# A change to a kernel

A Trainium2 kernel in raw Bass for eight cores. Each change is traced through the code before it is run; then its result is given, and at the end why.

## The inputs

From the reference program:

~~~python
kernel_name = 'mk_decoder_postln_d1_seqx_r8_474e57'
~~~

The reference program's inputs, by name, type and shape, before any split over the cores:

~~~text
x: float32 [8, 128, 512]
ctx_4096: float32 [8, 128, 512]
L0_attn_Wq: float32 [512, 512]
L0_attn_Wk: float32 [512, 128]
L0_attn_Wv: float32 [512, 128]
L0_attn_Wo: float32 [512, 512]
L0_xattn_Wq: float32 [512, 4096]
L0_xattn_Wk: float32 [512, 512]
L0_xattn_Wv: float32 [512, 512]
L0_xattn_Wo: float32 [4096, 512]
L0_ffn_gate_w: float32 [8, 512]
L0_ffn_base_w: float32 [512, 512]
L0_ffn_base_b: float32 [512]
L0_ffn_lora_A: float32 [8, 16, 512]
L0_ffn_lora_B: float32 [8, 512, 16]
~~~

## The kernel

This version passes the check below. Parts that the changes do not touch are left out, as marked.

~~~python
from contextlib import ExitStack
import numpy as np
import concourse.bass as bass
from concourse import mybir
F32 = mybir.dt.float32
F32R = mybir.dt.float32r
BF16 = mybir.dt.bfloat16
U32 = mybir.dt.uint32
ALU = mybir.AluOpType
ACT = mybir.ActivationFunctionType
AX_X = mybir.AxisListType.X
NCORES = 8
P = 128
B, T, D = 8, 128, 512
C = D // P
H, KV, HD = 32, 8, 16
GS = H // KV
HALF = HD // 2
KD = KV * HD
SLOT = 4 * HD
PAIRS = H // 2
NS = KV
QUAD = 2 * HD
XH, XG, XD = 32, 4, 128
HB = 4
QBLOCKS = XH // HB
BLOCK_G = XH // XG // HB
NU = XH // 2
XSCALE = float(XD) ** -0.5
KEYS = 2 * T
E, R, TOPK = 8, 16, 2
ER = E * R
SCALING = 2.0
EPS = 1e-5
MASKED = -1e30
C_COS, C_SIN, C_NSIN, C_IOTA = 0, HD, HD + HALF, HD + 2 * HALF
C_N = C_IOTA + E
XK, XV = 0, 1
def q_block(b):
    return 2 + b if b < 2 else 2 * b + 1
def o_block(b):
    return 4 + 2 * b if b < QBLOCKS - 1 else 2 + 2 * QBLOCKS - 1
BASE = 2 + 2 * QBLOCKS
LORA = BASE + 1
NW = LORA + 1
AG = ER + E
RAWS, SPLITS = 4, 6
EARLY = 4
def decoder(nc, x, xt_in, context, sa_wq, sa_wkv, sa_wo, stream, lora, base_b, table, out):
    with ExitStack() as ctx:
        def sbuf(name, shape, dt=F32, scope=ctx):
            return scope.enter_context(nc.sbuf_tensor(name, shape, dt))
        def sem(name):
            return ctx.enter_context(nc.semaphore(name))
        bank = [ctx.enter_context(nc.psum_tensor(f"bank{i}", [P, 512], F32)) for i in range(8)]
# ... lines 56 to 86 left out
        xt = sbuf("xt", [P, C, T], F32, sa)
        rot1 = sbuf("rot1", [P, 3, H // 2, HD], F32, sa)
        rot2 = sbuf("rot2", [P, 3, H // 2, HD], F32, sa)
        qpad = sbuf("qpad", [P, H, SLOT], F32R, sa)
        kpad = sbuf("kpad", [P, KV, 2, SLOT], F32R, sa)
        qt = sbuf("qt", [P, PAIRS, T], F32R, sa)
        kt = sbuf("kt", [P, KV, 2, T], F32R, sa)
        vpad = sbuf("vpad", [P, KV, 3 * HD], F32, sa)
        onepad = sbuf("onepad", [P, 3 * HD], F32, sa)
        smax = sbuf("smax", [P, 3, GS], F32, sa)
        share_of = sbuf("share_of", [P, 2, T], F32, sa)
# ... lines 98 to 111 left out
        xptl = sbuf("xptl", [P, 2, 2, 2 * T], F32R, xa)
        xoh = sbuf("xoh", [P, 2, 2 * T], F32R, xa)
        xol = sbuf("xol", [P, 2, 2 * T], F32R, xa)
        xmax = sbuf("xmax", [P, 2, 2], F32, xa)
        xsum = sbuf("xsum", [P, 2, 2, 2], F32, xa)
        bias = sbuf("bias", [1, D], F32, xa)
        lw = sbuf("lw", [P, T], F32, xa)
        x2t = sbuf("x2t", [P, C, T], F32, xa)
        wlow = sbuf("wlow", [P, ER], F32, xa)
        top = sbuf("top", [P, 8], F32, xa)
        topi = sbuf("topi", [P, 8], U32, xa)
        topf = sbuf("topf", [P, TOPK], F32, xa)
        share = sbuf("share", [P, 4], F32, xa)
        gates = sbuf("gates", [P, TOPK + 1, E], F32, xa)
        xa.close()
        made, consts_in, x_in, wo_in, cx_in = (
            sem(n) for n in ("made", "consts_in", "x_in", "wo_in", "cx_in"))
        wkv_in = [sem(f"wkv_in{half}") for half in range(2)]
        wq_in = [sem(f"wq_in{part}") for part in range(4)]
        raw_in = [sem(f"raw_in{s}") for s in range(RAWS)]
        first_keys_in = sem("first_keys_in")
        bias_in, stored = sem("bias_in"), sem("stored")
        w_hi, w_hi_dve, w_split = sem("w_hi"), sem("w_hi_dve"), sem("w_split")
        xt_landed, kv_ready, q_ready = sem("xt_landed"), sem("kv_ready"), sem("q_ready")
        kt_zeroed = sem("kt_zeroed")
        roped_k, roped_q, v_copied = sem("roped_k"), sem("roped_q"), sem("v_copied")
        kt_ready, kt_copied, qt_ready, qt_copied = (sem(n) for n in ("kt_ready", "kt_copied", "qt_ready", "qt_copied"))
        s_ready, max_set, exp_done = (sem(n) for n in ("s_ready", "max_set", "exp_done"))
        pt_ready, pt_copied, sum_ready, at_ready = (sem(n) for n in ("pt_ready", "pt_copied", "sum_ready", "at_ready"))
        at_copied, proj_ready = sem("at_copied"), sem("proj_ready")
        cx_hi, cx_split = sem("cx_hi"), sem("cx_split")
        x1_ready, x1t_ready, x1_hi, x1_split = (sem(n) for n in ("x1_ready", "x1t_ready", "x1_hi", "x1_split"))
        k_done, k_copied, kx_ready, k_hi, k_split = (sem(n) for n in ("k_done", "k_copied", "kx_ready", "k_hi", "k_split"))
        v_done, v_hi, v_split = sem("v_done"), sem("v_hi"), sem("v_split")
        xq_done, xq_copied, xqt_ready, xq_hi, xq_split = (
            sem(n) for n in ("xq_done", "xq_copied", "xqt_ready", "xq_hi", "xq_split"))
        xs_done, xmax_set, xexp_done, xp_normed = (sem(n) for n in ("xs_done", "xmax_set", "xexp_done", "xp_normed"))
        xpt_ready, xpt_hi, xpt_split = sem("xpt_ready"), sem("xpt_hi"), sem("xpt_split")
        xo_ready, xo_split, xout_done = sem("xo_ready"), sem("xo_split"), sem("xout_done")
        x2_ready, x2t_ready = sem("x2_ready"), sem("x2t_ready")
        x2t_copied = [sem(f"x2t_copied{a}") for a in range(2)]
        base_skip = sem("base_skip")
        ag_ready, top_set, top_exp, wlow_set = (sem(n) for n in ("ag_ready", "top_set", "top_exp", "wlow_set"))
        lw_ready, lw_copied, ff_ready, out_set = (sem(n) for n in ("lw_ready", "lw_copied", "ff_ready", "out_set"))
        var_ready, sd_ready, ff_done, left_set = (sem(n) for n in ("var_ready", "sd_ready", "ff_done", "left_set"))
        dve_chain = sem("dve_chain")
        block = ctx.enter_context(nc.Block())
        QB, KVB, QTB, KTB = (bank[0], bank[4]), bank[1], (bank[3], bank[7], bank[7], bank[5]), (bank[5], bank[6])
        SC, SUM, AT, WO_ACC = bank[0:3], bank[5], bank[6], bank[7]
        KB, VB, KXB, X1B = (bank[4], bank[0]), bank[1], bank[2], bank[3:5]
        XS, XPT, XO, XQT, XQ, XY = bank[0:2], bank[2:4], bank[4], bank[5], bank[6], bank[7]
        WARM_START, WARM_NORM = 10, 6
        X2B, FFB, AGB, LWB, IDLE = bank[0:2], bank[2:4], bank[4], bank[5], bank[6]
        def PT(w):
            return bank[3] if w == 0 or w % 2 else bank[4]
        def chunked(ap):
            return ap[:, :].rearrange("p (c n) -> p c n", c=C)
        def flat(ap):
            return ap.rearrange("p a b -> p (a b)")
        def raw_count(n):
            return 16 * (n // RAWS + 1)
        HALVES = [slice(a * (D // 2), (a + 1) * (D // 2)) for a in range(2)]
        def piece(tile, n, j):
            return tile[n % len(tile)][:, j, :]
        def base_rows(c):
            return raw[BASE % RAWS][:, c, :]
        def lora_rows():
            return flat(raw[LORA % RAWS][:])[:, 0:D]
        def gate_rows(c):
            return flat(raw[LORA % RAWS][:])[:, D + c * AG:D + (c + 1) * AG]
        PIECES = [(n, j) for n in range(BASE) for j in range(C)]
        DVE_PIECES = [(XK, 0), (XK, 1)] + [(XV, j) for j in range(C)]
        ACT_PIECES = [piece for piece in PIECES if piece not in DVE_PIECES]
        def piece_no(n, j):
            return n * C + j + 1
        def HIGH_SET(n, j):
            if (n, j) in DVE_PIECES:
                return w_hi_dve, DVE_PIECES.index((n, j)) + 1
            return w_hi, ACT_PIECES.index((n, j)) + 1
        @block.sync
        def _(sp):
            sp.dma_start(xt[:], xt_in).then_inc(xt_landed, 16)
            for half in range(2):
                chunks = slice(half * C // 2, (half + 1) * C // 2)
                sp.dma_start(wkv[:, chunks, :], sa_wkv[:, chunks, :]).then_inc(wkv_in[half], 16)
            sp.dma_start(consts[:], table).then_inc(consts_in, 16)
            for a in range(2):
                for half in range(2):
                    chunks = slice(half * C // 2, (half + 1) * C // 2)
                    sp.dma_start(wq[:, a, chunks, :], sa_wq[a, :, chunks, :]).then_inc(wq_in[2 * a + half], 16)
            sp.dma_start(cx_raw[:], context).then_inc(cx_in, 16)
            sp.dma_start(xin[:], x).then_inc(x_in, 16)
# ... lines 204 to 222 left out
        def _(pool):
# ... lines 224 to 231 left out
            pool.tensor_copy(identb[:], ident[:]).then_inc(made, 1)
            pool.memset(kpad[:, :, :, 3 * HD:].bitcast(F32), 0.0).then_inc(made, 1)
            pool.memset(qpad[:, :, 3 * HD:].bitcast(F32), 0.0).then_inc(made, 1)
            for side in (0, 2):
                pool.memset(vpad[:, :, side * HD:(side + 1) * HD], 0.0).then_inc(made, 1)
            for part in range(3):
                pool.memset(onepad[:, part * HD:(part + 1) * HD], float(part == 1)).then_inc(made, 1)
            pool.memset(ones[:], 1.0).then_inc(made, 1)
            pool.memset(eps[:], EPS).then_inc(made, 1)
# ... lines 241 to 249 left out
        def _(pe):
            def transpose_blocks(dst, srcs):
                for j, s in enumerate(srcs):
                    last = pe.transpose(dst[:, j * P:(j + 1) * P], s, ident[:])
                return last
            def passes(lh, ll, rh, rl):
                return [(ll, rh), (lh, rl), (lh, rh)]
            def run(o, ops, first=True, last=True):
                for i, (l, r) in enumerate(ops):
                    mm = pe.matmul(o, l, r, start=(first and i == 0), stop=(last and i == len(ops) - 1),
                                   skip_group_check=True)
                return mm
            def times_block(sh, sl, n, chunks=range(C)):
                ops = []
                for c in chunks:
                    ops += passes(sh[:, c, :], sl[:, c, :], wh[n % SPLITS][:, c, :], wl[n % SPLITS][:, c, :])
                return ops
            def warm_up(n, unread_bank=bank[4]):
                column, row = (nc.const_aps.tensor(1.0, [P, width], BF16) for width in (1, 512))
                for _ in range(n):
                    pe.matmul(unread_bank[0:1, :], column, row, start=True, stop=True)
            def project_kv():
                pe.wait_ge(xt_landed, 16)
                for c in range(C):
                    if c % (C // 2) == 0:
                        pe.wait_ge(wkv_in[c // (C // 2)], 16)
                    mm = pe.matmul(KVB[:, 0:2 * KD], xt[:, c, :], wkv[:, c, :], start=(c == 0), stop=(c == C - 1))
                mm.then_inc(kv_ready, 1)
            def project_q(a, half):
                pe.wait_ge(wq_in[2 * a + half], 16)
                for c in range(half * C // 2, (half + 1) * C // 2):
                    mm = pe.matmul(QB[a][:, 0:D // 2], xt[:, c, :], wq[:, a, c, :],
                                   start=(c == 0), stop=(c == C - 1), skip_group_check=True)
                if half == 1:
                    mm.then_inc(q_ready, 1)
            def add_x():
                pe.wait_ge(x_in, 16)
                pe.wait_ge(qt_copied, 3)
                pe.matmul(WO_ACC[:], ident[:], xin[:], start=True, stop=False, skip_group_check=True)
            def transpose_k(half):
                if half == 0:
                    pe.wait_ge(roped_k, 1)
                transpose_blocks(KTB[half], [flat(kpad[:, g]).bitcast(F32) for g in range(4 * half, 4 * half + 4)])\
                    .then_inc(kt_ready, 1)
            def transpose_q(part):
                pe.wait_ge(roped_q, part // 2 + 1)
                if part == 2:
                    pe.wait_ge(qt_copied, 2)
                if part == 3:
                    pe.wait_ge(kt_copied, 2)
                transpose_blocks(QTB[part], [flat(qpad[:, 2 * j:2 * j + 2, :]).bitcast(F32)
                                             for j in range(4 * part, 4 * part + 4)]).then_inc(qt_ready, 1)
            def scores(w):
                if w % 2 == 0:
                    pe.wait_ge(qt_copied, w // 2 + 1)
                if w % 4 == 0:
                    pe.wait_ge(kt_copied, 2 * (w // 4 + 1))
                if w == 1:
                    pe.wait_ge(v_copied, 1)
                if w >= 3:
                    pe.wait_ge(exp_done, w - 2)
                pe.matmul(SC[w % 3][:], identb[:], maskb[:].unsqueeze(1).to_broadcast([P, GS, T]),
                          start=True, stop=False, skip_group_check=True)
                for j in range(2):
                    mm = pe.matmul(SC[w % 3][:, 2 * j * T:2 * (j + 1) * T], qt[:, 2 * w + j, :], flat(kt[:, w]),
                                   start=False, stop=(j == 1), skip_group_check=True)
                mm.then_inc(s_ready, 1)
            def transpose_probs(w):
                pe.wait_ge(exp_done, w + 1)
                if w == 0:
                    pe.wait_ge(qt_copied, 1)
                elif w == 2:
                    pe.wait_ge(roped_q, 2)
                else:
                    pe.wait_ge(pt_copied, max(w - 1, 1))
                transpose_blocks(PT(w), [probs[:, w % 2, j, :] for j in range(GS)]).then_inc(pt_ready, 1)
            def by_quadrant(o, c, stationary):
                for e in range(2):
                    for quad in range(4):
                        w, i = 2 * c + quad // 2, 2 * (quad % 2) + e
                        mm = pe.matmul(o[quad * QUAD:(quad + 1) * QUAD, 0:T], stationary(w, (1 - e) * HD),
                                       pt[:, w % 4, i, :], start=(e == 0), stop=(e == 1), skip_group_check=True)
                return mm
            def weigh_values(c):
                pe.wait_ge(pt_copied, 2 * c + 2)
                if c == 0:
                    pe.wait_ge(qt_copied, 4)
                    pe.wait_ge(kt_copied, 4)
                    pe.wait_ge(made, 12)
                else:
                    pe.wait_ge(at_copied, c)
                by_quadrant(SUM, c, lambda w, o: onepad[:, o:o + QUAD]).then_inc(sum_ready, 1)
                by_quadrant(AT, c, lambda w, o: vpad[:, w, o:o + QUAD]).then_inc(at_ready, 1)
            def project_out(c):
                pe.wait_ge(at_copied, c + 1)
                if c == 0:
                    pe.wait_ge(wo_in, 16)
                mm = pe.matmul(WO_ACC[:], attn_t[:, c, :], wo[:, c, :], start=False, stop=(c == C - 1),
                               skip_group_check=True)
                if c == C - 1:
                    mm.then_inc(proj_ready, 1)
            def project_keys(src, chunks=range(C)):
                for c in chunks:
                    if src == 0:
                        if c == 0:
                            pe.wait_ge(pt_copied, NS - 1)
                        pe.wait_ge(cx_split, 1)
                        pe.wait_ge(w_split, piece_no(XK, c))
                    else:
                        pe.wait_ge(x1_split, 2)
                    mm = run(KB[src][:], times_block(*((cxh, cxl), (xth, xtl))[src], XK, (c,)), c == 0, c == C - 1)
                    if c == C - 1:
                        mm.then_inc(k_done, 1)
            def project_values(src, chunks=range(C)):
                for c in chunks:
                    if src == 0:
                        pe.wait_ge(exp_done, NS)
                        pe.wait_ge(w_split, piece_no(XV, c))
                    elif c == 0:
                        pe.wait_ge(v_split, 1)
                    mm = run(VB[:], times_block(*((cxh, cxl), (xth, xtl))[src], XV, (c,)), c == 0, c == C - 1)
                    if c == C - 1:
                        mm.then_inc(v_done, 1)
            def transpose_keys(src):
                pe.wait_ge(k_copied, src + 1)
                if src == 1:
                    pe.wait_ge(k_split, 1)
                transpose_blocks(KXB, [kraw[:, g * XD:(g + 1) * XD] for g in range(XG)]).then_inc(kx_ready, 1)
            def transpose_x1():
                for a in range(2):
                    pe.wait_ge(x1_ready, a + 1)
                    transpose_blocks(X1B[a], [x1[:, c * P:(c + 1) * P] for c in (2 * a, 2 * a + 1)]).then_inc(x1t_ready, 1)
            def project_queries(b, halves=(0, 1)):
                n = q_block(b)
                for half in halves:
                    pe.wait_ge(w_split, piece_no(n, 2 * half + 1))
                    if half == 0:
                        if b == 0:
                            pe.wait_ge(x1_split, 2)
                            pe.wait_ge(at_copied, C)
                        else:
                            pe.wait_ge(xq_copied, b)
                    mm = run(XQ[:], times_block(xth, xtl, n, range(2 * half, 2 * half + 2)), half == 0, half == 1)
                    if half == 1:
                        mm.then_inc(xq_done, 1)
            def transpose_queries(b):
                pe.wait_ge(xq_copied, b + 1)
                if b >= 1:
                    pe.wait_ge(xq_split, b)
                transpose_blocks(XQT, [qraw[:, j * XD:(j + 1) * XD] for j in range(HB)]).then_inc(xqt_ready, 1)
# ... lines 400 to 414 left out
            def cross_transpose(u):
                pe.wait_ge(xp_normed, u + 1)
                if u >= 2:
                    pe.wait_ge(xpt_split, u - 1)
                transpose_blocks(XPT[u % 2], [xp[:, u % 2, j, s * T:(s + 1) * T] for s in range(2) for j in range(2)])\
                    .then_inc(xpt_ready, 1)
            def cross_values(u):
                g = u // 2 // BLOCK_G
                pe.wait_ge(xpt_split, u + 1)
                if u >= 1:
                    pe.wait_ge(xo_split, u)
                ops = []
                for s in range(2):
                    ops += passes(vh[:, s, g, :], vl[:, s, g, :], xpth[:, u % 2, s, :], xptl[:, u % 2, s, :])
                run(XO[:, 0:2 * T], ops).then_inc(xo_ready, 1)
            def cross_out(u):
                n = o_block(u // 2)
                pe.wait_ge(xo_split, u + 1)
                if u % 2 == 0:
                    pe.wait_ge(w_split, piece_no(n, C - 1))
                ops = []
                for j in range(2):
                    cols, h = slice(j * T, (j + 1) * T), 2 * (u % 2) + j
                    ops += passes(xoh[:, u % 2, cols], xol[:, u % 2, cols],
                                  wh[n % SPLITS][:, h, :], wl[n % SPLITS][:, h, :])
                run(XY[:], ops, u == 0, u == NU - 1).then_inc(xout_done, 1)
# ... lines 441 to 445 left out
            transpose_k(0)
            transpose_k(1)
            project_q(1, 0)
            transpose_q(0)
            project_q(1, 1)
            scores(0)
            transpose_q(1)
            scores(1)
            scores(2)
            transpose_probs(0)
            scores(3)
            transpose_probs(1)
            transpose_q(2)
            transpose_q(3)
            scores(4)
            add_x()
            transpose_probs(2)
            scores(5)
            weigh_values(0)
            transpose_probs(3)
            scores(6)
            transpose_probs(4)
            scores(7)
            weigh_values(1)
            transpose_probs(5)
            project_out(0)
            transpose_probs(6)
            weigh_values(2)
            project_out(1)
            transpose_probs(7)
            project_keys(0, (0, 1))
            weigh_values(3)
            project_out(2)
            project_keys(0, (2, 3))
            project_out(3)
            project_values(0, range(C - 1))
            transpose_keys(0)
            project_values(0, (C - 1,))
            transpose_x1()
            project_keys(1)
            project_queries(0)
            transpose_keys(1)
            project_values(1, (0,))
            transpose_queries(0)
            project_values(1, (1, 2, 3))
            cross_scores(0)
            project_queries(1)
            cross_scores(1)
            for u in range(NU):
                b = u // 2 + 2
                if u == 0:
                    cross_transpose(0)
                if u % 2 == 0 and b - 1 < QBLOCKS:
                    transpose_queries(b - 1)
                if 1 <= u < NU - 1:
                    cross_scores(u + 1)
                if u >= 1:
# ... lines 503 to 538 left out
        def _(act):
            pieces = iter(ACT_PIECES)
            def copy(o, i, scale=1.0):
                return act.activation(o, i, ACT.Copy, scale=scale)
            def weights_high(count):
                for _ in range(count):
                    n, j = next(pieces, (None, None))
                    if n is None:
                        return
                    if j == 0 or n == XK:
                        act.wait_ge(raw_in[n % RAWS], raw_count(n))
                        if n == EARLY:
                            act.wait_ge(proj_ready, 1)
                        if n >= SPLITS:
                            act.wait_ge(*LAST_USE(n - SPLITS))
                    copy(piece(wh, n, j), piece(raw, n, j)).then_inc(w_hi, 1)
            def LAST_USE(n):
                if n == XK:
                    return k_done, 2
                if n == XV:
                    return v_done, 2
                for b in range(QBLOCKS):
                    if n == q_block(b):
                        return xq_done, b + 1
                    if n == o_block(b):
                        return xout_done, 2 * b + 2
            def exponentials(g):
                act.wait_ge(max_set, g + 1)
                if g >= 2:
                    act.wait_ge(pt_ready, g - 1)
                for i in range(GS):
                    last = act.activation(probs[:, g % 2, i, :], SC[g % 3][:, i * T:(i + 1) * T], ACT.Exp,
                                          bias=smax[:, g % 3, i:i + 1])
                last.then_inc(exp_done, 1)
            def keys_in_blocks(half):
                act.wait_ge(kt_ready, half + 1)
                for u in range(2):
                    rows = slice(u * SLOT, (u + 1) * SLOT)
                    copy(kt[rows, 4 * half:4 * half + 4, u, :],
                         KTB[half][rows, :].rearrange("p (g t) -> p g t", g=4)).then_inc(kt_copied, 1)
            def queries_scaled(part):
                act.wait_ge(qt_ready, part + 1)
                copy(qt[:, 4 * part:4 * part + 4, :], chunked(QTB[part]), HD ** -0.5).then_inc(qt_copied, 1)
            def probs_copy(g):
                act.wait_ge(pt_ready, g + 1)
                if g >= 4:
                    act.wait_ge(at_ready, g // 2 - 1)
                copy(pt[:, g % 4], chunked(PT(g))).then_inc(pt_copied, 1)
            def keys_copy(src):
                act.wait_ge(k_done, src + 1)
                if src == 1:
                    act.wait_ge(kx_ready, 1)
                copy(kraw[:], KB[src][:]).then_inc(k_copied, 1)
            def keys_high(src):
                act.wait_ge(kx_ready, src + 1)
                copy(kh[:, :, src * T:(src + 1) * T], chunked(KXB)).then_inc(k_hi, 1)
            def values_high(src):
                act.wait_ge(v_done, src + 1)
                copy(vh[:, src], chunked(VB)).then_inc(v_hi, 1)
            def queries_copy(b):
                act.wait_ge(xq_done, b + 1)
                if b >= 1:
                    act.wait_ge(xqt_ready, b)
                copy(qraw[:], XQ[:], XSCALE).then_inc(xq_copied, 1)
            def queries_high(b):
                act.wait_ge(xqt_ready, b + 1)
                if b >= 2:
                    act.wait_ge(xs_done, 2 * (b - 1))
                copy(xqh[:, b % 2], chunked(XQT)).then_inc(xq_hi, 1)
            def cross_exp(u):
                act.wait_ge(xmax_set, u + 1)
                for j in range(2):
                    s = XS[u % 2][:, j * KEYS:(j + 1) * KEYS]
                    last = act.activation(s, s, ACT.Exp, bias=xmax[:, u % 2, j:j + 1],
                                          accum_out=xsum[:, u % 2, 0, j:j + 1])
                last.then_inc(xexp_done, 1)
            def cross_pt_high(u):
                act.wait_ge(xpt_ready, u + 1)
                if u >= 2:
                    act.wait_ge(xo_ready, u - 1)
                copy(xpth[:, u % 2], XPT[u % 2][:, :].rearrange("p (s n) -> p s n", s=2)).then_inc(xpt_hi, 1)
            brought = iter(range(6))
            def bring_table(function):
                i = next(brought)
                act.activation(unread[:, i:i + 1], eps[:], function)
            def deviation(k):
                act.wait_ge(var_ready, k + 1)
                act.activation(rms[:, k, 0:1], meanvar[:, k, 1:2], ACT.Sqrt, bias=eps[:]).then_inc(sd_ready, 1)
            def rows_high(banks, ready, done):
                for a in range(2):
                    act.wait_ge(ready, a + 1)
                    copy(xth[:, 2 * a:2 * a + 2, :], banks[a][:, 0:2 * T].rearrange("p (c n) -> p c n", c=2)).then_inc(done, 1)
            act.wait_ge(made, 14)
            bring_table(ACT.Exp)
            act.wait_ge(kt_zeroed, 2)
            keys_in_blocks(0)
            act.wait_ge(roped_k, 1)
            copy(vpad[:, :, HD:2 * HD], KVB[:, KD:2 * KD].rearrange("p (g d) -> p g d", g=KV)).then_inc(v_copied, 1)
            keys_in_blocks(1)
            queries_scaled(0)
            queries_scaled(1)
            exponentials(0)
            exponentials(1)
            probs_copy(0)
            exponentials(2)
            probs_copy(1)
            queries_scaled(2)
            queries_scaled(3)
            exponentials(3)
            act.wait_ge(cx_in, 16)
            copy(cxh[:], cx_raw[:]).then_inc(cx_hi, 1)
            probs_copy(2)
            exponentials(4)
            weights_high(2)
            probs_copy(3)
            exponentials(5)
            probs_copy(4)
            exponentials(6)
            probs_copy(5)
            exponentials(7)
            probs_copy(6)
            probs_copy(7)
            bring_table(ACT.Sqrt)
            keys_copy(0)
            weights_high(4)
            deviation(0)
            weights_high(2)
            rows_high(X1B, x1t_ready, x1_hi)
            bring_table(ACT.Exp)
            weights_high(2)
            values_high(0)
            keys_high(0)
            keys_copy(1)
            weights_high(4)
            queries_copy(0)
            keys_high(1)
            queries_high(0)
            values_high(1)
            weights_high(1)
            cross_exp(0)
            weights_high(2)
            queries_copy(1)
            weights_high(1)
            for u in range(NU):
                b = u // 2 + 2
                if u == 0:
                    cross_pt_high(0)
                if u % 2 == 0 and b - 1 < QBLOCKS:
                    queries_high(b - 1)
                if u >= 1:
                    cross_pt_high(u)
                if u + 1 < NU:
                    cross_exp(u + 1)
                if u % 2 == 1 and b < QBLOCKS:
                    queries_copy(b)
                weights_high(2)
                weights_high(2)
            bring_table(ACT.Sqrt)
            deviation(1)
            bring_table(ACT.Exp)
            act.wait_ge(x2t_ready, 2)
            copy(x2t[:, 2:4, :], X2B[1][:, 0:2 * T].rearrange("p (c n) -> p c n", c=2)).then_inc(x2t_copied[1], 1)
            act.wait_ge(top_set, 1)
            act.activation(share[:, 1:2], share[:, 0:1], ACT.Exp).then_inc(top_exp, 1)
            bring_table(ACT.Sqrt)
            act.wait_ge(lw_ready, 1)
            copy(lw[:], LWB[:, 0:T]).then_inc(lw_copied, 1)
            deviation(2)
            act.wait_ge(ff_done, 1)
            act.activation(y[:, HALVES[1]], FFB[1][:, 0:D // 2], ACT.Identity, bias=shift[:], scale=rms[:, 2, 1:2])\
                .then_inc(out_set, 1)
            act.wait_ge(out_set, 1)
            act.dma_start(out[:, HALVES[1]], y[:, HALVES[1]]).then_inc(stored, 16)
        @block.vector
        def _(dve):
            chain = [0]
            def link(ins):
                chain[0] += 1
                ins.then_inc(dve_chain, 1)
                dve.wait_ge(dve_chain, chain[0])
            def low(o, whole, high):
                return dve.tensor_tensor(o, whole, high.bitcast(F32), ALU.subtract)
            def rotate(src, heads, part):
                v = src.rearrange("p (h d) -> p h d", h=heads)
                r1, r2 = rot1[:, part, 0:heads, :], rot2[:, part, 0:heads, :]
                cos = consts[:, C_COS:C_COS + HD].unsqueeze(1).to_broadcast([P, heads, HD])
                nsin = consts[:, C_NSIN:C_NSIN + HALF].unsqueeze(1).to_broadcast([P, heads, HALF])
                sin = consts[:, C_SIN:C_SIN + HALF].unsqueeze(1).to_broadcast([P, heads, HALF])
                dve.tensor_tensor(r1, v, cos, ALU.mult)
                dve.tensor_tensor(r2[:, :, 0:HALF], v[:, :, HALF:], nsin, ALU.mult)
                link(dve.tensor_tensor(r2[:, :, HALF:], v[:, :, 0:HALF], sin, ALU.mult))
                link(dve.tensor_tensor(r1, r1, r2, ALU.add))
                return r1
            def rope_k():
                whole = rotate(KVB[:, 0:KD], KV, 2)
                for u in range(2):
                    last = dve.tensor_copy(kpad[:, :, u, 0:2 * HD].rearrange("p g (two d) -> p g two d", two=2),
                                           whole.unsqueeze(2).to_broadcast([P, KV, 2, HD]))
                link(last)
                low(kpad[:, :, :, 2 * HD:3 * HD], whole.unsqueeze(2).to_broadcast([P, KV, 2, HD]), kpad[:, :, :, 0:HD])\
                    .then_inc(roped_k, 1)
            def rotate_q(a):
                dve.wait_ge(q_ready, a + 1)
                return rotate(QB[a][:, 0:D // 2], H // 2, a)
            def split_q(a, whole):
                o = qpad[:, a * H // 2:(a + 1) * H // 2, :].rearrange("p h (four d) -> p h four d", four=4)
                link(dve.tensor_copy(o[:, :, 0:3:2, :], whole.unsqueeze(2).to_broadcast([P, H // 2, 2, HD])))
                low(o[:, :, 1, :], whole, o[:, :, 0, :]).then_inc(roped_q, 1)
            def context_low():
                dve.wait_ge(cx_hi, 1)
                low(cxl[:], cx_raw[:], cxh[:]).then_inc(cx_split, 1)
            dve_pieces = iter(DVE_PIECES)
            def weight_high():
                n, j = next(dve_pieces)
                if n == XK:
                    dve.wait_ge(first_keys_in, 16)
                elif j == 0:
                    dve.wait_ge(raw_in[n % RAWS], raw_count(n))
                dve.tensor_copy(piece(wh, n, j), piece(raw, n, j)).then_inc(w_hi_dve, 1)
            def negated_maximum(g):
                dve.wait_ge(s_ready, g + 1)
                if g >= 3:
                    dve.wait_ge(exp_done, g - 2)
                dve.tensor_reduce(smax[:, g % 3, :], chunked(SC[g % 3]), AX_X, ALU.max, negate=True).then_inc(max_set, 1)
            def attn_normalized(c):
                dve.wait_ge(sum_ready, c + 1)
                link(dve.reciprocal(share_of[:, c % 2, :], SUM[:, 0:T]))
                dve.wait_ge(at_ready, c + 1)
                dve.tensor_tensor(attn_t[:, c, :], AT[:, 0:T], share_of[:, c % 2, :], ALU.mult).then_inc(at_copied, 1)
            def statistics(k, sources, ready=None):
                for a, src in enumerate(sources):
                    if ready:
                        dve.wait_ge(ready, a + 1)
                    last = dve.bn_stats(stats[:, a, :], src)
                link(last)
                dve.bn_aggr(meanvar[:, k, :], stats[:, 0:len(sources), :]).then_inc(var_ready, 1)
                dve.wait_ge(var_ready, k + 1)
                root, r, inverse = rms[:, k, 0:1], rms[:, k, 1:2], rms[:, k, 2:3]
                link(dve.tensor_scalar(inverse, meanvar[:, k, 1:2], EPS, None, ALU.add))
                link(dve.reciprocal(inverse, inverse))
                dve.wait_ge(sd_ready, k + 1)
                dve.tensor_scalar(r, root, inverse, -0.5, ALU.mult, ALU.mult)
                link(dve.tensor_scalar(squares[:, k:k + 1], root, inverse, root, ALU.mult, ALU.mult))
                link(dve.tensor_scalar(r, squares[:, k:k + 1], -3.0, r, ALU.add, ALU.mult))
            def normalized(k, o, src):
                return dve.tensor_scalar(o, src, meanvar[:, k, 0:1], rms[:, k, 1:2], ALU.subtract, ALU.mult)
            def layer_norm(k, src, done):
                statistics(k, (src[:],))
                for a in range(2):
                    normalized(k, x1[:, HALVES[a]], src[:, HALVES[a]]).then_inc(done, 1)
            def rows_low(banks, high, done):
                for a in range(2):
                    dve.wait_ge(high, a + 1)
                    s = slice(2 * a, 2 * a + 2)
                    low(xtl[:, s, :], banks[a][:, 0:2 * T].rearrange("p (c n) -> p c n", c=2), xth[:, s, :]).then_inc(done, 1)
            def keys_low(src):
                dve.wait_ge(k_hi, src + 1)
                s = slice(src * T, (src + 1) * T)
                low(kl[:, :, s], chunked(KXB), kh[:, :, s]).then_inc(k_split, 1)
            def values_low(src):
                dve.wait_ge(v_hi, src + 1)
                low(vl[:, src], chunked(VB), vh[:, src]).then_inc(v_split, 1)
            def queries_low(b):
                dve.wait_ge(xq_hi, b + 1)
                low(xql[:, b % 2], chunked(XQT), xqh[:, b % 2]).then_inc(xq_split, 1)
            def cross_max(u):
                dve.wait_ge(xs_done, u + 1)
                if u >= 2:
                    dve.wait_ge(xexp_done, u - 1)
                dve.tensor_reduce(xmax[:, u % 2, :], XS[u % 2][:, :].rearrange("p (j k) -> p j k", j=2), AX_X, ALU.max,
                                  negate=True).then_inc(xmax_set, 1)
            def cross_norm(u):
                dve.wait_ge(xexp_done, u + 1)
                if u >= 2:
                    dve.wait_ge(xpt_ready, u - 1)
                link(dve.reciprocal(xsum[:, u % 2, 1, :], xsum[:, u % 2, 0, :]))
                for j in range(2):
                    last = dve.tensor_scalar(xp[:, u % 2, j, :], XS[u % 2][:, j * KEYS:(j + 1) * KEYS],
                                             xsum[:, u % 2, 1, j:j + 1], None, ALU.mult)
                last.then_inc(xp_normed, 1)
            def cross_pt_low(u):
                dve.wait_ge(xpt_hi, u + 1)
                low(xptl[:, u % 2], XPT[u % 2][:, :].rearrange("p (s n) -> p s n", s=2), xpth[:, u % 2]).then_inc(xpt_split, 1)
            def split_out(u):
                dve.wait_ge(xo_ready, u + 1)
                if u >= 2:
                    dve.wait_ge(xout_done, u - 1)
                link(dve.tensor_copy(xoh[:, u % 2], XO[:, 0:2 * T]))
                low(xol[:, u % 2], XO[:, 0:2 * T], xoh[:, u % 2]).then_inc(xo_split, 1)
            for u in range(2):
                dve.memset(kt[u * SLOT:(u + 1) * SLOT, :, 1 - u, :].bitcast(F32), 0.0).then_inc(kt_zeroed, 1)
            dve.wait_ge(consts_in, 16)
            dve.wait_ge(kv_ready, 1)
            rope_k()
            split_q(0, rotate_q(0))
            negated_maximum(0)
            negated_maximum(1)
            second_half = rotate_q(1)
            negated_maximum(2)
            split_q(1, second_half)
            negated_maximum(3)
            weight_high()
            negated_maximum(4)
            weight_high()
            context_low()
            negated_maximum(5)
            weight_high()
            negated_maximum(6)
            attn_normalized(0)
            negated_maximum(7)
            weight_high()
            attn_normalized(1)
            weight_high()
            attn_normalized(2)
            weight_high()
            attn_normalized(3)
            dve.wait_ge(proj_ready, 1)
            layer_norm(0, WO_ACC, x1_ready)
            rows_low(X1B, x1_hi, x1_split)
            values_low(0)
            keys_low(0)
            keys_low(1)
            queries_low(0)
            cross_max(0)
            values_low(1)
            cross_norm(0)
            cross_max(1)
            cross_pt_low(0)
            queries_low(1)
            cross_norm(1)
            for u in range(1, NU):
                split_out(u - 1)
                if u + 1 < NU:
                    cross_max(u + 1)
                if u % 2 == 0 and u // 2 + 1 < QBLOCKS:
                    queries_low(u // 2 + 1)
                cross_pt_low(u)
# ... lines 876 to 882 left out
            dve.wait_ge(ag_ready, 1)
            link(dve.max(top[:], AGB[:, ER:AG]))
            dve.tensor_tensor(share[:, 0:1], top[:, 1:2], top[:, 0:1], ALU.subtract).then_inc(top_set, 1)
            link(dve.max_index(topi[:], top[:], AGB[:, ER:AG]))
            link(dve.tensor_copy(topf[:], topi[:, 0:TOPK]))
            for i in range(TOPK):
                last = dve.tensor_scalar(gates[:, i], consts[:, C_IOTA:C_IOTA + E], topf[:, i:i + 1], None, ALU.is_equal)
            link(last)
            dve.wait_ge(top_exp, 1)
            dve.tensor_scalar(share[:, 2:3], share[:, 1:2], 1.0, 1.0 / SCALING, ALU.add, ALU.mult)
            link(dve.scalar_tensor_tensor(gates[:, 2], gates[:, 1], share[:, 1:2], gates[:, 0], ALU.mult, ALU.add))
            link(dve.reciprocal(share[:, 3:4], share[:, 2:3]))
            dve.scalar_tensor_tensor(wlow[:].rearrange("p (e r) -> p e r", e=E),
                                     AGB[:, 0:ER].rearrange("p (e r) -> p e r", e=E), share[:, 3:4],
                                     gates[:, 2].unsqueeze(2).to_broadcast([P, E, R]), ALU.mult, ALU.mult)\
                .then_inc(wlow_set, 1)
            statistics(2, [b[:, 0:D // 2] for b in FFB], ff_ready)
# ... lines 900 to 902 left out
def _rows_by_chunk(w):
    return np.ascontiguousarray(w.reshape(-1, P, w.shape[1]).transpose(1, 0, 2))
def _stream(wq, wk, wv, wo, base_w):
    blocks = {XK: _rows_by_chunk(wk), XV: _rows_by_chunk(wv), BASE: _rows_by_chunk(base_w.T)}
    for b in range(QBLOCKS):
        blocks[q_block(b)] = _rows_by_chunk(wq[:, b * HB * XD:(b + 1) * HB * XD])
        blocks[o_block(b)] = _rows_by_chunk(wo[b * HB * XD:(b + 1) * HB * XD, :])
    return np.stack([blocks[n] for n in range(LORA)])
def _table():
    inv = (1.0 / np.float32(500000.0) ** (np.arange(0, HD, 2, dtype=np.float32) / np.float32(HD))).astype(np.float32)
    angle = np.arange(T, dtype=np.float32)[:, None] * inv[None, :]
    cos, sin = np.cos(angle), np.sin(angle)
    iota = np.broadcast_to(np.arange(E, dtype=np.float32), (T, E))
    return np.ascontiguousarray(np.concatenate([cos, cos, sin, -sin, iota], axis=1).astype(np.float32))
def kernel(x, ctx_4096, L0_attn_Wq, L0_attn_Wk, L0_attn_Wv, L0_attn_Wo, L0_xattn_Wq, L0_xattn_Wk, L0_xattn_Wv,
# ... lines 918 to 937 left out
    args = [nc.dram_tensor(f"in_{n}", maps[0][n].shape, F32, kind="ExternalInput").ap()
            for n in ("x", "xt", "context", "wq", "wkv", "wo", "stream", "lora", "base_b", "table")]
    o = nc.dram_tensor("out", (T, D), F32, kind="ExternalOutput").ap()
# ... lines 941 to 944 left out
~~~

## The check

Each version is built for the chip and then run in the instruction-level simulator with its race detector on. The run must end, and the outputs must be finite and agree with the reference within bounds. A version can fail by a data race, a semaphore race, a deadlock, NaN or inf, wrong values, a read of memory that it has not written, or a refusal by the build. The simulator fills memory that was never written with NaN and refuses most reads of bytes that still belong to an earlier tile.

## Change 1, to the kernel above

~~~diff
--- before.py
+++ after.py
@@ -136,6 +136,7 @@
         kt_zeroed = sem("kt_zeroed")
         roped_k, roped_q, v_copied = sem("roped_k"), sem("roped_q"), sem("v_copied")
         kt_ready, kt_copied, qt_ready, qt_copied = (sem(n) for n in ("kt_ready", "kt_copied", "qt_ready", "qt_copied"))
+        second_kt_copied = sem("second_kt_copied")
         s_ready, max_set, exp_done = (sem(n) for n in ("s_ready", "max_set", "exp_done"))
         pt_ready, pt_copied, sum_ready, at_ready = (sem(n) for n in ("pt_ready", "pt_copied", "sum_ready", "at_ready"))
         at_copied, proj_ready = sem("at_copied"), sem("proj_ready")
@@ -157,7 +158,7 @@
         dve_chain = sem("dve_chain")
         block = ctx.enter_context(nc.Block())
         QB, KVB, QTB, KTB = (bank[0], bank[4]), bank[1], (bank[3], bank[7], bank[7], bank[5]), (bank[5], bank[6])
-        SC, SUM, AT, WO_ACC = bank[0:3], bank[5], bank[6], bank[7]
+        SC, SUM, AT, WO_ACC = (bank[2], bank[1], bank[0]), bank[5], bank[6], bank[7]
         KB, VB, KXB, X1B = (bank[4], bank[0]), bank[1], bank[2], bank[3:5]
         XS, XPT, XO, XQT, XQ, XY = bank[0:2], bank[2:4], bank[4], bank[5], bank[6], bank[7]
         WARM_START, WARM_NORM = 10, 6
@@ -292,7 +293,7 @@
                 transpose_blocks(KTB[half], [flat(kpad[:, g]).bitcast(F32) for g in range(4 * half, 4 * half + 4)])\
                     .then_inc(kt_ready, 1)
             def transpose_q(part):
-                pe.wait_ge(roped_q, part // 2 + 1)
+                pe.wait_ge(roped_q, min(part, 2) + 1)
                 if part == 2:
                     pe.wait_ge(qt_copied, 2)
                 if part == 3:
@@ -302,8 +303,10 @@
             def scores(w):
                 if w % 2 == 0:
                     pe.wait_ge(qt_copied, w // 2 + 1)
-                if w % 4 == 0:
-                    pe.wait_ge(kt_copied, 2 * (w // 4 + 1))
+                if w == 0:
+                    pe.wait_ge(kt_copied, 2)
+                if w == 4:
+                    pe.wait_ge(second_kt_copied, 2)
                 if w == 1:
                     pe.wait_ge(v_copied, 1)
                 if w >= 3:
@@ -319,7 +322,7 @@
                 if w == 0:
                     pe.wait_ge(qt_copied, 1)
                 elif w == 2:
-                    pe.wait_ge(roped_q, 2)
+                    pe.wait_ge(roped_q, 3)
                 else:
                     pe.wait_ge(pt_copied, max(w - 1, 1))
                 transpose_blocks(PT(w), [probs[:, w % 2, j, :] for j in range(GS)]).then_inc(pt_ready, 1)
@@ -334,7 +337,7 @@
                 pe.wait_ge(pt_copied, 2 * c + 2)
                 if c == 0:
                     pe.wait_ge(qt_copied, 4)
-                    pe.wait_ge(kt_copied, 4)
+                    pe.wait_ge(second_kt_copied, 2)
                     pe.wait_ge(made, 12)
                 else:
                     pe.wait_ge(at_copied, c)
@@ -470,9 +473,9 @@
             transpose_probs(5)
             project_out(0)
             transpose_probs(6)
+            transpose_probs(7)
             weigh_values(2)
             project_out(1)
-            transpose_probs(7)
             project_keys(0, (0, 1))
             weigh_values(3)
             project_out(2)
@@ -570,12 +573,11 @@
                     last = act.activation(probs[:, g % 2, i, :], SC[g % 3][:, i * T:(i + 1) * T], ACT.Exp,
                                           bias=smax[:, g % 3, i:i + 1])
                 last.then_inc(exp_done, 1)
-            def keys_in_blocks(half):
-                act.wait_ge(kt_ready, half + 1)
+            def keys_in_blocks():
+                act.wait_ge(kt_ready, 1)
                 for u in range(2):
                     rows = slice(u * SLOT, (u + 1) * SLOT)
-                    copy(kt[rows, 4 * half:4 * half + 4, u, :],
-                         KTB[half][rows, :].rearrange("p (g t) -> p g t", g=4)).then_inc(kt_copied, 1)
+                    copy(kt[rows, 0:4, u, :], KTB[0][rows, :].rearrange("p (g t) -> p g t", g=4)).then_inc(kt_copied, 1)
             def queries_scaled(part):
                 act.wait_ge(qt_ready, part + 1)
                 copy(qt[:, 4 * part:4 * part + 4, :], chunked(QTB[part]), HD ** -0.5).then_inc(qt_copied, 1)
@@ -631,10 +633,9 @@
             act.wait_ge(made, 14)
             bring_table(ACT.Exp)
             act.wait_ge(kt_zeroed, 2)
-            keys_in_blocks(0)
+            keys_in_blocks()
             act.wait_ge(roped_k, 1)
             copy(vpad[:, :, HD:2 * HD], KVB[:, KD:2 * KD].rearrange("p (g d) -> p g d", g=KV)).then_inc(v_copied, 1)
-            keys_in_blocks(1)
             queries_scaled(0)
             queries_scaled(1)
             exponentials(0)
@@ -659,8 +660,8 @@
             probs_copy(6)
             probs_copy(7)
             bring_table(ACT.Sqrt)
+            weights_high(4)
             keys_copy(0)
-            weights_high(4)
             deviation(0)
             weights_high(2)
             rows_high(X1B, x1t_ready, x1_hi)
@@ -718,9 +719,9 @@
                 dve.wait_ge(dve_chain, chain[0])
             def low(o, whole, high):
                 return dve.tensor_tensor(o, whole, high.bitcast(F32), ALU.subtract)
-            def rotate(src, heads, part):
+            def rotate(src, heads, part, first=0):
                 v = src.rearrange("p (h d) -> p h d", h=heads)
-                r1, r2 = rot1[:, part, 0:heads, :], rot2[:, part, 0:heads, :]
+                r1, r2 = rot1[:, part, first:first + heads, :], rot2[:, part, first:first + heads, :]
                 cos = consts[:, C_COS:C_COS + HD].unsqueeze(1).to_broadcast([P, heads, HD])
                 nsin = consts[:, C_NSIN:C_NSIN + HALF].unsqueeze(1).to_broadcast([P, heads, HALF])
                 sin = consts[:, C_SIN:C_SIN + HALF].unsqueeze(1).to_broadcast([P, heads, HALF])
@@ -737,13 +738,22 @@
                 link(last)
                 low(kpad[:, :, :, 2 * HD:3 * HD], whole.unsqueeze(2).to_broadcast([P, KV, 2, HD]), kpad[:, :, :, 0:HD])\
                     .then_inc(roped_k, 1)
-            def rotate_q(a):
+            def rotate_q(a, parts):
                 dve.wait_ge(q_ready, a + 1)
-                return rotate(QB[a][:, 0:D // 2], H // 2, a)
-            def split_q(a, whole):
-                o = qpad[:, a * H // 2:(a + 1) * H // 2, :].rearrange("p h (four d) -> p h four d", four=4)
-                link(dve.tensor_copy(o[:, :, 0:3:2, :], whole.unsqueeze(2).to_broadcast([P, H // 2, 2, HD])))
+                n = H // 4 * len(parts)
+                first = H // 4 * parts[0]
+                return rotate(QB[a][:, first * HD:(first + n) * HD], n, a, first)
+            def split_q(part, whole, parts):
+                n = H // 4 * parts
+                o = qpad[:, part * H // 4:part * H // 4 + n, :].rearrange("p h (four d) -> p h four d", four=4)
+                link(dve.tensor_copy(o[:, :, 0:3:2, :], whole.unsqueeze(2).to_broadcast([P, n, 2, HD])))
                 low(o[:, :, 1, :], whole, o[:, :, 0, :]).then_inc(roped_q, 1)
+            def second_keys_in_blocks():
+                dve.wait_ge(kt_ready, 2)
+                for u in range(2):
+                    rows = slice(u * SLOT, (u + 1) * SLOT)
+                    dve.tensor_copy(kt[rows, 4:, u, :], KTB[1][rows, :].rearrange("p (g t) -> p g t", g=4))\
+                        .then_inc(second_kt_copied, 1)
             def context_low():
                 dve.wait_ge(cx_hi, 1)
                 low(cxl[:], cx_raw[:], cxh[:]).then_inc(cx_split, 1)
@@ -830,22 +840,24 @@
             dve.wait_ge(consts_in, 16)
             dve.wait_ge(kv_ready, 1)
             rope_k()
-            split_q(0, rotate_q(0))
+            for part in range(2):
+                split_q(part, rotate_q(0, (part,)), 1)
+            second_keys_in_blocks()
             negated_maximum(0)
             negated_maximum(1)
-            second_half = rotate_q(1)
+            second_half = rotate_q(1, (0, 1))
             negated_maximum(2)
-            split_q(1, second_half)
+            split_q(2, second_half, 2)
             negated_maximum(3)
             weight_high()
             negated_maximum(4)
             weight_high()
+            negated_maximum(5)
+            attn_normalized(0)
+            negated_maximum(6)
+            weight_high()
+            negated_maximum(7)
             context_low()
-            negated_maximum(5)
-            weight_high()
-            negated_maximum(6)
-            attn_normalized(0)
-            negated_maximum(7)
             weight_high()
             attn_normalized(1)
             weight_high()
~~~

### Trace

**Step 1. The hunks, in order.**
- New semaphore `second_kt_copied`.
- `SC` becomes (bank2, bank1, bank0) where it was banks 0, 1, 2.
- `transpose_q` waits `roped_q` at min(part, 2)+1, so 1, 2, 3, 3.
- `scores`: w=0 waits `kt_copied` 2; w=4 waits `second_kt_copied` 2.
- `transpose_probs(2)` waits `roped_q` 3.
- `weigh_values(0)` waits `second_kt_copied` 2 in place of `kt_copied` 4.
- PE runs `transpose_probs(7)` before `weigh_values(2)`.
- ACT keeps only the first half of the keys (bank5).
- ACT runs `weights_high(4)` before `keys_copy(0)`.
- `rotate` gains `first`; `rotate_q` and `split_q` work in quarters of the heads.
- DVE gains `second_keys_in_blocks` (bank6 to `kt`).
- DVE order: query half 0 in two parts, then the second keys; `attn_normalized(0)`, `context_low` and one `weight_high` move.

**Step 2. Which heads does each query part cover?** H//4 = 8. `rotate_q(0, (0,))` gives n=8, first=0, source `QB[0][:, 0:128]`, scratch `rot1[:, 0, 0:8]`. `rotate_q(0, (1,))` gives first=8, source columns 128:256, scratch 8:16. `rotate_q(1, (0, 1))` gives n=16, first=0, columns 0:256, scratch `rot1[:, 1, 0:16]`. The third dimension of `rot1` is H//2 = 16, so all fit. `split_q` writes `qpad` heads 0:8, 8:16, then with part=2, n=16, heads 16:32. `rope_k` still uses index 2 with eight heads and the default `first=0`. The trip for part 1 overwrites no scratch that the unlinked `low` of part 0 still reads, since 8:16 and 0:8 are disjoint. Inside each rotation the add follows `link` on the last multiply; the `low` follows `link` on the copy into `qpad`. The same-engine read-after-write that the Trainium skill's VectorE page says needs a semaphore has one.

**Step 3. Do the counts of `roped_q` match?** Three increments exist, all from DVE. `transpose_q(0)` reads heads 0..7 and waits 1; part 1 reads 8..15 and waits 2; part 2 reads 16..23 and part 3 24..31, both waiting 3. Every part's heads are written before its wait passes. `transpose_probs(2)` writes bank4 = `QB[1]`; count 3 follows the whole rotation of `QB[1]`, so bank4 is free of DVE reads.

**Step 4. Is each score bank free at its first write?** `scores(0)` writes bank2, which no printed instruction has used before it. `scores(1)` stays on bank1 = `KVB`, waiting `v_copied` 1, which ACT raises after `roped_k` 1; both readers are done. `scores(2)` now writes bank0 = `QB[0]`, read by DVE in two parts. It waits `qt_copied` 2, raised by `queries_scaled(1)` after `qt_ready` 2, after `transpose_q(1)`, after `roped_q` 2, which follows both rotations. The collision with PSUM reads is therefore excluded. From w=3, `exp_done` w-2 covers the score three back: scores(3) reuses bank2 after exp(0), scores(7) reuses bank1 after exp(4). The reducing DVE read is ordered by `max_set` before each exponential. All users index `SC[g % 3]`, so they agree on the bank.

**Step 5. What follows on those banks?** The last scores are w=5 on bank0, w=6 on bank2, w=7 on bank1. `transpose_keys(0)` writes `KXB` = bank2 after `k_copied` 1; ACT raises that after all exponentials in its FIFO, and its own `k_done` wait follows PE work. Bank1 as `VB` waits `exp_done` 8. Bank0 as `KB[1]` waits `x1_split` 2, far later. All three are ordered.

**Step 6. The second keys.** DVE waits `kt_ready` 2, and `transpose_k(1)` needs only `roped_k` 1, so no wait returns to DVE. For u=0 rows 0:64 and for u=1 rows 64:128; the destination `kt[rows, 4:, u, :]` is [64, 4, 128], and the source has 512 columns split as [64, 4, 128]. DVE may read fp32 PSUM and write F32R SBUF, as it does in `keys_low`. The `memset` fills block 1-u of the same rows, disjoint from block u. `scores(4)` is the first reader of groups 4..7, and waits both increments; 5..7 follow it on PE. Bank6 is next written by `AT` in `weigh_values(0)`, after the same wait. Bank5 there is covered too: the first keys by `kt_copied` 2 in `scores(0)`, `QTB[3]` by `qt_copied` 4. Printed `kt_copied` waits never exceed its remaining two increments; `transpose_q(3)` asks 2.

**Step 7. Can the earlier `transpose_probs(7)` deadlock?** It waits `exp_done` 8 and `pt_copied` 6. Exp(7) needs `max_set` 8 and `pt_ready` 6; `transpose_probs(5)` is already behind PE. `probs_copy(5)`, ahead of exp(7) on ACT, needs `pt_ready` 6 and `at_ready` 1. On DVE maximum 7 comes before `attn_normalized(1)`, and needs `s_ready` 8 and `exp_done` 5 only. `scores(7)` precedes it on PE. So no cycle. Bank3 last held PT(5), whose copy is `pt_copied` 6. `probs_copy(7)` writes pt slot 3 after `at_ready` 2, when `weigh_values(1)` has read slots 2 and 3; `weigh_values(2)` reads slots 0 and 1.

**Step 8. Does the earlier `attn_normalized(0)` block DVE?** It comes before maximum 6 and waits on `weigh_values(0)`. On PE that follows `scores(5)` and needs `pt_copied` 2, `qt_copied` 4, the second keys and `made` 12. `scores(6)` comes later. `qt_copied` 4 needs `roped_q` 3, given before maximum 3. `weigh_values(1)` then needs `at_copied` 1, now earlier. No cycle. Probes of the tail: `weigh_values(2)` waits `at_copied` 2 from `attn_normalized(1)`, which needs only `weigh_values(1)`.

**Step 9. `context_low` and the weights on DVE.** `cx_hi` comes on ACT after exp(3), so the later wait is met. `cx_split` is first awaited by `project_keys(0)`, after `weigh_values(2)`, and nothing before that needs it. `weight_high` is still called six times for six `DVE_PIECES`, in the same order; `HIGH_SET` numbers are unchanged.

**Step 10. `weights_high(4)` before `keys_copy(0)`.** After the first two pieces come (2,0) to (2,3). Their one wait is `raw_in[2]` at 16; `EARLY` is 4 and `SPLITS` is 6, so no other applies. Could `raw_in[2]` depend on `k_copied`? The sync lines that load it are left out, as are the buffer scopes; no printed line shows such a dependency. Slot 2 of `wh` has its first use here, and the guard for reused storage begins at n=4. `deviation(0)` still precedes the next group, and the Sqrt table load stays ahead of it.

**Step 11. Forecast.** No fault was met in the printed lines. The riskiest new access is `scores(2)` on bank0, which DVE reads for the queries in two parts; `pe.wait_ge(qt_copied, w // 2 + 1)` with `roped_q` 2 behind it closes it. Next is the DVE write of `kt`, closed by `pe.wait_ge(second_kt_copied, 2)`. What remains is the unseen lines. A pass is expected.

Verdict before the run: it passes the check (chance of passing: 90 in 100).

### Result

The version passed the check. It also gave the right result on a Trainium2 chip.

## Why change 1 passed

A near version failed with a data race:

~~~text
PsumBankConflict: PSUM bank conflict (core 0): PE WRITE(bank0) and the earlier DVE READ(bank0) both use PSUM bank 0, partitions 0-31, and nothing orders them: the earlier instruction is DVE instruction #18 and engine PE is only synchronized with DVE instructions through #15.
Prior Instruction I-1652 : DVE TensorTensor out=[dt.float32@rot2_set+136:[[768, 128], [16, 8], [1, 8]]] in=[dt.float32@bank0_set+128:[[512, 128], [16, 8], [1, 8]], dt.float32@consts_set+16:[[40, 128], [0, 8], [1, 8]]] op=AluOpType.mult  update:S[dve_chain]++1
[cut]
~~~

From that version to this one:

~~~diff
--- before.py
+++ after.py
@@ -159,5 +159,5 @@
         block = ctx.enter_context(nc.Block())
         QB, KVB, QTB, KTB = (bank[0], bank[4]), bank[1], (bank[3], bank[7], bank[7], bank[5]), (bank[5], bank[6])
-        SC, SUM, AT, WO_ACC = bank[0:3], bank[5], bank[6], bank[7]
+        SC, SUM, AT, WO_ACC = (bank[2], bank[1], bank[0]), bank[5], bank[6], bank[7]
         KB, VB, KXB, X1B = (bank[4], bank[0]), bank[1], bank[2], bank[3:5]
         XS, XPT, XO, XQT, XQ, XY = bank[0:2], bank[2:4], bank[4], bank[5], bank[6], bank[7]
~~~

The easiest place to break is bank0. It is `QB[0]`, and DVE now rotates it in two parts. `roped_q` 1 is raised after part 0, while part 1 still has bank0 to read.

The near version kept `SC = bank[0:3]`, so `scores(0)` wrote bank0. Its `qt_copied` 1 reaches back only to `roped_q` 1. The message names a DVE multiply into `rot2_set+136` that reads `bank0_set+128`: part 1's `sin` multiply, since heads start at 8 and 8 × 16 = 128. PE was synchronized with DVE only through #15, and the read is #18. The PE instruction is not printed, but it is a matmul of `scores(0)`: DVE #15 is the `low` that raises `roped_q` 1, and `transpose_q(1)`, the next PE work after `scores(0)`, already waits for `roped_q` 2.

With `SC` as (bank2, bank1, bank0), the first writer of bank0 after the query projection that filled it is `scores(2)`. Its `pe.wait_ge(qt_copied, w // 2 + 1)` asks for 2, which needs `queries_scaled(1)`, then `transpose_q(1)`, then `roped_q` 2. Both rotations are over by then.

In the earlier kernel, one undivided rotation preceded `roped_q` 1, which protected bank0. The deciding rule is in the Trainium skill's PSUM page: semaphore-guard by bank × quadrant, even for disjoint columns, as a colliding PE write and DVE read is a hardware error. The near version on a chip: not run.

The trace in hindsight. The forecast was right. Step 4 decided it: it follows `scores(2)` on bank0 back to `roped_q` 2, the order the near version lacked. Step 2's heads (0:8, 8:16, 16:32), step 3's three increments, step 7's `exp_done` 8 and `pt_copied` 6, and step 9's six calls for six pieces recount correctly.

Step 10 left the loading of `raw_in[2]` open because the sync lines are left out; the simulator and chip runs finishing with right results settle that it causes no hang here. Step 4's words on bank2 cover printed instructions only; the clean race check settles bank2 for the unseen ones.

To carry over. When a producer's signal is split into parts and the scratch bank it reads is reused, check that the first writer of that bank waits for the last part's signal, not merely for the part whose data it consumes.
